# A change to a kernel

A Trainium2 kernel in Tile for eight cores. Each change is traced through the code before it is run; then its result is given, and at the end why.

## The inputs

From the reference program:

~~~python
kernel_name = 'mk_cond_resid_d2_seqx_r2_10ffca'
_drawn_inputs = setup_float32
def setup_float32(seed: int=0):
    np.random.seed(seed)
    _w = jnp.asarray
    def _rec_inputs():
        import jax
        import jax.numpy as jnp
        _rk = jax.random.key(0)
        x = -7.109e-05 + 0.9999 * jax.random.normal(jax.random.fold_in(_rk, 1), (8, 1024, 512), jnp.float32)
        _lenS = 1024 - jax.random.randint(jax.random.fold_in(_rk, 7), (8,), 0, max(1, 1024 // 4) + 1, jnp.int32)
        _lenS2 = 1024 - jax.random.randint(jax.random.fold_in(_rk, 8), (8,), 0, max(1, 1024 // 4) + 1, jnp.int32)
        cond_1024 = -0.00356592 + 0.997978 * jax.random.normal(jax.random.fold_in(_rk, 11), (8, 512), jnp.float32)
        return (x, cond_1024)
    x, cond_1024 = _rec_inputs()
    def _L0_cond_setup():
        import jax, jax.numpy as jnp
        import numpy as np
        import math
        N, T, D, H = (128, 256, 512, 512)
        key = jax.random.key(0)
        k1, k2, k3, k4 = jax.random.split(key, 4)
        x = jax.random.normal(k1, (N, T, D), dtype=jnp.float32)
        h0 = jax.random.normal(k2, (N, H), dtype=jnp.float32)
        Wx = jax.random.normal(k3, (D, H), dtype=jnp.float32) / math.sqrt(D)
        Wh = jax.random.normal(k4, (H, H), dtype=jnp.float32) / math.sqrt(H)
        b = jnp.zeros((H,), dtype=jnp.float32)
        return {'x': x, 'h0': h0, 'Wx': Wx, 'Wh': Wh, 'b': b}
    _L0_cond_all = _L0_cond_setup()
    _L0_cond_in = {k: v for k, v in _L0_cond_all.items() if k in ('Wx', 'Wh', 'b')}
    del _L0_cond_all
    def _L1_cond_setup():
        import jax, jax.numpy as jnp
        import numpy as np
        N, T, D, H = (128, 256, 512, 512)
        key = jax.random.key(0)
        k1, k2, k3, k4 = jax.random.split(key, 4)
        x = jax.random.normal(k1, (N, T, D), dtype=jnp.float32)
        h0 = jax.random.normal(k2, (N, H), dtype=jnp.float32)
        Wx = jax.random.normal(k3, (D, H), dtype=jnp.float32) / np.sqrt(D)
        Wh = jax.random.normal(k4, (H, H), dtype=jnp.float32) / np.sqrt(H)
        b = jnp.zeros((H,), dtype=jnp.float32)
        return {'x': x, 'h0': h0, 'Wx': Wx, 'Wh': Wh, 'b': b}
    _L1_cond_all = _L1_cond_setup()
    _L1_cond_in = {k: v for k, v in _L1_cond_all.items() if k in ('Wx', 'Wh', 'b')}
    del _L1_cond_all
    return {'x': x, 'cond_1024': cond_1024, 'L0_cond_Wx': _L0_cond_in['Wx'], 'L0_cond_Wh': _L0_cond_in['Wh'], 'L0_cond_b': _L0_cond_in['b'], 'L1_cond_Wx': _L1_cond_in['Wx'], 'L1_cond_Wh': _L1_cond_in['Wh'], 'L1_cond_b': _L1_cond_in['b']}
def setup_float32(seed=0):
    import zlib
    import numpy as np
    out = dict(_drawn_inputs(seed))
    spreads = {'L0_cond_b': (0.0, 0.1), 'L1_cond_b': (0.0, 0.1)}
    factors = {}
    for name, (base, spread) in spreads.items():
        noise = np.random.default_rng([zlib.crc32(name.encode()), seed]).standard_normal(out[name].shape)
        drawn = base * np.exp(spread * noise) if base else spread * noise
        out[name] = jnp.asarray(drawn.astype(out[name].dtype))
    for name, factor in factors.items():
        out[name] = (out[name] * factor).astype(out[name].dtype)
    return out
def setup_inputs():
    return {k: jnp.asarray(v).astype(jnp.bfloat16) for k, v in setup_float32(0).items()}
~~~

## The kernel

This version passes the check below.

~~~python
import concourse.bass as bass
import concourse.tile as tile
from concourse import mybir
from concourse.libnrt import PhysicalAddress, get_dma_mask_from_physical, logical_to_physical_core_id
from concourse.masks import make_identity
BF = mybir.dt.bfloat16
F32 = mybir.dt.float32
AF = mybir.ActivationFunctionType
ALU = mybir.AluOpType
ET = mybir.EngineType
T = 1024
D = 512
K = 4
L = 22
C = (T + L - 1) // L
NP = L // 2
CL = T - (C - 1) * L
WARM = (14, 13)
WARMUPS = 6
TOL = D * 2.0 ** -16
def input_shard_spec():
    return {
        "x": (("core_a", "core_b", "hbm"), None, None),
        "cond_1024": (("core_a", "core_b", "hbm"), None),
    }
def cols(j):
    return C if j < CL else C - 1
def kernel(tc, ins, outs):
    nc = tc.nc
    x = ins["x"][0]
    out = outs[0][:, :, :]
    import contextlib
    st = contextlib.ExitStack()
    with st:
        pool = st.enter_context(tc.sbuf_pool(name="sb", bufs=1))
        wpool = st.enter_context(tc.sbuf_pool(name="warm", bufs=2))
        ps_chain = st.enter_context(tc.psum_pool(name="psc", bufs=1))
        ps_xw = st.enter_context(tc.psum_pool(name="psx", bufs=2))
        ps_tr = st.enter_context(tc.psum_pool(name="pst", bufs=2))
        rows = pool.tile([2 * C, NP, D], BF, name="rows")
        xs = [rows[:, i] for i in range(NP)]
        rows1 = pool.tile([C, NP, D], BF, name="rows1")
        own = [(rows[0:C] if j % 2 == 0 else rows1[:])[:, j // 2] for j in range(L)]
        wx = [pool.tile([128, K, D], BF, name=f"wx{l}") for l in range(2)]
        wh = [pool.tile([128, K, D], BF, name=f"wh{l}") for l in range(2)]
        bT = [pool.tile([128, K], BF, name=f"b{l}") for l in range(2)]
        h0T = pool.tile([128, K], BF, name="h0T")
        def load_x(engs, i, m=1):
            n = cols(2 * i)
            for jj in range(2):
                src = bass.AP(x.tensor, x.offset + (2 * i + jj) * D, [[L * D, n], [2 * D, m], [1, D]])
                engs[jj].dma_start(out=rows[jj * C:jj * C + n, i:i + m], in_=src)
        def load_w(eng, t, name, ks=range(K)):
            src = ins[name].rearrange("(k p) h -> p k h", p=128)
            ks = list(ks)
            eng.dma_start(out=t[:, ks[0]:ks[-1] + 1], in_=src[:, ks[0]:ks[-1] + 1])
        seq = [L - WARM[0] + s for s in range(WARM[0])] + list(range(L - WARM[0]))
        pairs = []
        for j in seq:
            if j // 2 not in pairs:
                pairs.append(j // 2)
        warmer = pool.tile([128, 512], BF, name="warmer")
        ident = pool.tile([128, 128], BF, name="ident")
        ones = pool.tile([128, 128], BF, name="ones")
        nc.vector.memset(warmer[:], 0.0)
        nc.vector.memset(rows[:, CL // 2:NP], 0.0)
        nc.vector.memset(ones[:], 1.0)
        make_identity(nc, ident[:])
        load_x([nc.sync, nc.scalar], pairs[0])
        load_w(nc.sync, wx[0], "L0_cond_Wx")
        load_x([nc.sync, nc.scalar], pairs[1])
        load_w(nc.scalar, wh[0], "L0_cond_Wh")
        with nc.allow_non_contiguous_dma(reason="bias columns"):
            nc.gpsimd.dma_start(out=bT[0][:], in_=ins["L0_cond_b"].rearrange("(k p) -> p k", p=128))
            nc.gpsimd.dma_start(out=h0T[:], in_=ins["cond_1024"][0].rearrange("(k p) -> p k", p=128))
            nc.gpsimd.dma_start(out=bT[1][:], in_=ins["L1_cond_b"].rearrange("(k p) -> p k", p=128))
        for i, m in ((6, 1), (7, 1), (8, 3), (0, 4)):
            load_x([nc.sync, nc.sync], i, m)
        load_w(nc.sync, wx[1], "L1_cond_Wx")
        load_w(nc.sync, wh[1], "L1_cond_Wh")
        xT = [pool.tile([128, K, 2, C], BF, name=f"xT{i}") for i in range(NP)]
        x2T = [pool.tile([128, K, 2, C], BF, name=f"x2T{i}") for i in range(NP)]
        xw = [[pool.tile([128, K, C], F32, name=f"xw{l}_{j}") for j in range(L)] for l in range(2)]
        hT = [[pool.tile([128, K, 2, C], BF, name=f"hT{l}_{i}") for i in range(NP)] for l in range(2)]
        wend = [pool.tile([128, K, C], BF, name=f"wend{l}") for l in range(2)]
        okl = pool.tile([128, 2], F32, name="okl")
        ok_mine = pool.tile([128, 1], F32, name="ok_mine")
        ok_all = pool.tile([128, 8, 1], F32, name="ok_all")
        ok_i = pool.tile([128, 1], mybir.dt.int32, name="ok_i")
        big = pool.tile([2 * C, 7, NP, D], BF, name="big")
        chain = [[ps_chain.tile([128, K, 128], F32, name=f"ch{l}{q}")[:, :, 0:C] for q in range(2)] for l in range(2)]
        def busy(n):
            for _ in range(n):
                pw = ps_xw.tile([128, 512], F32, name="pw", tag="pxw")
                nc.tensor.matmul(pw[:], lhsT=warmer[:, :128], rhs=warmer[:], start=True, stop=True)
        pts = {}
        def transposes(i, half):
            if half == 0:
                pts[i] = ps_tr.tile([128, K, 2 * C], BF, name="ptr", tag="pt")
            pt = pts[i]
            for m in (2 * half, 2 * half + 1):
                nc.tensor.transpose(pt[:, m, :], xs[i][:, m * 128:(m + 1) * 128], ident[0:2 * C, 0:2 * C])
            if half == 1:
                nc.vector.tensor_copy(xT[i][:].rearrange("p k j c -> p k (j c)"), pt[:])
        def xw_unit(l, j, direct=None):
            src = (xT if l == 0 else x2T)[j // 2]
            p = ps_xw.tile([128, K, 128], F32, name="pxw", tag="pxw")
            for m in range(K):
                for k in range(K):
                    nc.tensor.matmul(p[:, m, 0:C], lhsT=wx[l][:, k, m * 128:(m + 1) * 128],
                                     rhs=src[:, k, j % 2], start=(k == 0), stop=(k == K - 1))
            if direct is not None:
                nc.vector.tensor_tensor(out=chain[l][direct % 2][:, :, 1:C], in0=p[:, :, 0:C - 1],
                                        in1=bT[l][:].unsqueeze(2).to_broadcast([128, K, C - 1]), op=ALU.add)
            nc.vector.tensor_tensor(out=xw[l][j][:], in0=p[:, :, 0:C],
                                    in1=bT[l][:].unsqueeze(2).to_broadcast([128, K, C]), op=ALU.add)
        def add_out(j):
            i, jj = j // 2, j % 2
            nc.vector.tensor_tensor(out=x2T[i][:, :, jj], in0=x2T[i][:, :, jj], in1=hT[1][i][:, :, jj], op=ALU.add)
        def evac_out(j, p):
            h = D // 2
            nc.vector.tensor_copy(own[j][:, 0:h], p[:, 0:h])
            nc.scalar.activation(own[j][:, h:D], p[:, h:D], AF.Copy)
        def out_rows_unit(j):
            p = ps_tr.tile([128, D], BF, name="pout", tag="pt")[0:C]
            for m in range(K):
                nc.tensor.transpose(p[:, m * 128:(m + 1) * 128], x2T[j // 2][:, m, j % 2], ident[:])
            evac_out(j, p)
        def out_first():
            p = ps_tr.tile([128, D], F32, name="pfirst", tag="pt")[0:C]
            for t, start in ((x2T, True), (hT[1], False)):
                for m in range(K):
                    nc.tensor.matmul(p[:, m * 128:(m + 1) * 128], lhsT=t[0][:, m, 0], rhs=ident[:],
                                     start=start and m == 0, stop=not start and m == K - 1, skip_group_check=True)
            evac_out(0, p)
        state = {}
        def seed(l, s):
            W = WARM[l]
            q = s % 2
            if s < W:
                j = L - W + s
                nc.vector.tensor_copy(chain[l][q][:, :, 1:C], xw[l][j][:, :, 0:C - 1])
            else:
                nc.vector.tensor_copy(chain[l][q], xw[l][s - W][:])
        def step(l, s):
            W = WARM[l]
            q = s % 2
            warm = s < W
            lo = 1 if warm else 0
            if warm:
                dst = wend[l] if s == W - 1 else wpool.tile([128, K, C], BF, name=f"hw{l}", tag=f"hw{l}")
                dap = dst[:, :, lo:C]
                nxt = lambda k, a: dst[:, k, a:C]
            else:
                j = s - W
                dst = hT[l][j // 2]
                dap = dst[:, :, j % 2, :]
                nxt = lambda k, a: dst[:, k, j % 2, a:C]
            if s == 0:
                nc.scalar.activation(dap, xw[l][L - W][:, :, 0:C - 1], AF.Tanh)
            else:
                prev = state[l]
                for m in range(K):
                    for k in range(K):
                        nc.tensor.matmul(chain[l][q][:, m, lo:C], lhsT=wh[l][:, k, m * 128:(m + 1) * 128],
                                         rhs=prev(k, lo), start=False, stop=(k == K - 1), skip_group_check=True)
                nc.scalar.activation(dap, chain[l][q][:, :, lo:C], AF.Tanh)
            state[l] = nxt
        def check_layer(l):
            d = pool.tile([128, K, C - 1], F32, name=f"d{l}")
            d2 = pool.tile([128, K, C - 1], BF, name=f"dd{l}")
            eng = nc.gpsimd if l == 0 else nc.vector
            eng.tensor_tensor(out=d[:], in0=hT[l][NP - 1][:, :, 1, 0:C - 1], in1=wend[l][:, :, 1:C], op=ALU.subtract)
            eng.tensor_tensor(out=d2[:], in0=d[:], in1=d[:], op=ALU.mult)
            p = ps_tr.tile([128, C - 1], F32, name="pchk", tag="pt")
            for k in range(K):
                nc.tensor.matmul(p[:], lhsT=ones[:], rhs=d2[:, k], start=(k == 0), stop=(k == K - 1))
            le = pool.tile([128, C - 1], F32, name=f"le{l}")
            nc.vector.tensor_scalar(le[:], p[:], TOL, None, op0=ALU.is_le)
            nc.vector.tensor_reduce(out=okl[:, l:l + 1], in_=le[:], axis=mybir.AxisListType.X, op=ALU.min)
        def pos(l, s):
            return L - WARM[l] + s if s < WARM[l] else s - WARM[l]
        def add_x2(j):
            i, jj = j // 2, j % 2
            nc.vector.tensor_tensor(out=x2T[i][:, :, jj], in0=xT[i][:, :, jj], in1=hT[0][i][:, :, jj], op=ALU.add)
        S1, S2 = WARM[0] + L, WARM[1] + L
        first2 = L - WARM[1]
        with tc.manual_schedule(engines={ET.PE, ET.Activation, ET.DVE}):
            busy(WARMUPS)
            transposes(pairs[0], 0)
            transposes(pairs[0], 1)
            for l in range(2):
                for q in range(2):
                    nc.tensor.matmul(chain[l][q], lhsT=warmer[:, :128], start=True, stop=True, skip_group_check=True,
                                     rhs=warmer[:, :K * C].rearrange("p (a b) -> p a b", a=K))
            busy(1)
            xw_unit(0, seq[0])
            step(0, 0)
            transposes(pairs[1], 0)
            transposes(pairs[1], 1)
            xw_unit(0, seq[1], direct=1)
            xw_unit(0, seq[2], direct=2)
            s2 = 0
            backlog = 0
            for s in range(1, S1):
                j = s - WARM[0]
                step(0, s)
                if s == 1:
                    transposes(pairs[2], 0)
                    transposes(pairs[2], 1)
                if s + 2 < L:
                    xw_unit(0, seq[s + 2])
                if j - 1 >= first2:
                    xw_unit(1, j - 1)
                elif s + 2 >= L:
                    xw_unit(1, backlog)
                    backlog += 1
                if j >= 0:
                    add_x2(j)
                if j - 1 > first2:
                    seed(1, j - 1 - first2)
                if s + 2 < S1:
                    seed(0, s + 2)
                if s == 2:
                    transposes(pairs[3], 0)
                    transposes(pairs[3], 1)
                elif s > 2 and (s + 5) // 2 < NP:
                    transposes(pairs[(s + 5) // 2], 1 - s % 2)
                if s == 4:
                    for l in range(2):
                        nc.vector.tensor_copy(wend[l][:, :, 0:1], h0T[:].unsqueeze(2))
                if j - 2 >= first2:
                    step(1, s2)
                    s2 += 1
            xw_unit(1, L - 1)
            step(1, s2)
            seed(1, s2 + 1)
            seed(1, s2 + 2)
            xw_unit(1, backlog)
            backlog += 1
            check_layer(0)
            for s in range(s2 + 1, S2):
                j = s - WARM[1]
                step(1, s)
                if j == 0:
                    out_first()
                elif j >= 2:
                    out_rows_unit(j - 1)
                if backlog < first2 and (j < 0 or j >= 4):
                    xw_unit(1, backlog)
                    backlog += 1
                if j >= 1:
                    add_out(j)
                if s + 2 < S2:
                    seed(1, s + 2)
            out_rows_unit(L - 1)
            check_layer(1)
            nc.vector.tensor_tensor(out=ok_mine[:], in0=okl[:, 0:1], in1=okl[:, 1:2], op=ALU.min)
        def out_rows(j, r):
            return bass.AP(out.tensor, out.offset + (r[0] * T + j) * D, [[L * D, cols(j)], [T * D, len(r)], [1, D]])
        def out_own(i, m, jj):
            return bass.AP(out.tensor, out.offset + (2 * i + jj) * D, [[L * D, cols(2 * i)], [2 * D, m], [1, D]])
        with tc.collective(replica_groups=[list(range(8))], shared_outs=[big[:], ok_all[:]], sems=L + 1) as cc:
            for arm in tc.SwitchCoreId([ET.Pool, ET.SP], n=512):
                rank = arm.logical % 8
                if rank == 0:
                    cc.wait_entry_barrier(synchronizes=[big[:]])
                    inc = 0
                    for r in range(1, 8):
                        src = logical_to_physical_core_id(arm.logical + r, arm.node_id_4)
                        mask = get_dma_mask_from_physical(src, arm.pa.phys)
                        inc += bin(mask).count("1")
                    def send_own(i0, m, jj):
                        n = cols(2 * i0)
                        nc.sync.dma_start(out=out_own(i0, m, jj), in_=(rows1 if jj else rows)[0:n, i0:i0 + m])
                    groups = {5: (1, 2), 11: (3, 3), 15: (6, 2), 19: (8, 2)}
                    for j in range(L):
                        if j < 2 or j >= L - 2:
                            send_own(j // 2, 1, j % 2)
                        p0 = (j % 2) * C
                        src = big[p0:p0 + C, :, j // 2, :]
                        cc.wait_inc(cc.sems[j], inc, acquire=[src])
                        nc.sync.dma_start(out=out_rows(j, range(1, 8)), in_=src[0:cols(j)])
                        if j in groups:
                            for jj in range(2):
                                send_own(*groups[j], jj)
                else:
                    dst = logical_to_physical_core_id(arm.logical - rank, arm.node_id_4)
                    pa = PhysicalAddress.from_phys(dst, arm.node_id_4)
                    mask = get_dma_mask_from_physical(arm.pa.phys, dst)
                    for j in range(L):
                        p0 = (j % 2) * C
                        cc.remote_dma(big[p0:p0 + C, rank - 1, j // 2, :], own[j], remote_sem=cc.sems[j], pid=pa.pnc,
                                      routing_id=pa.rid, dma_engine_mask=mask)
            inc = cc.remote_dma_broadcast_einops(ok_all[:], ok_mine[:], remote_sem=cc.sems[L], repeat="R p f -> S p R f")
            cc.wait_inc(cc.sems[L], inc, acquire=[ok_all[:]])
        okm = pool.tile([128, 1], F32, name="okm")
        nc.vector.tensor_reduce(out=okm[:], in_=ok_all[:, :, 0], axis=mybir.AxisListType.X, op=ALU.min)
        nc.vector.tensor_copy(ok_i[:], okm[:])
        ok = nc.values_load(ok_i[0:1, 0:1], min_val=0, max_val=1)
        with tc.If(ok == 0):
            hb = [pool.tile([128, K], BF, name=f"hb{n}") for n in range(2)]
            pre = pool.tile([128, K], F32, name="pre")
            fb = big[0:C, 0, 0:8, :]
            for l in range(2):
                if l == 1:
                    for j in range(L):
                        add_x2(j)
                        xw_unit(1, j)
                nc.vector.tensor_copy(hb[0][:], h0T[:])
                with tc.For_i(0, C, 1) as c:
                    for j in range(L):
                        p = ps_tr.tile([128, K], F32, name="pseq", tag="pt")
                        for m in range(K):
                            for k in range(K):
                                nc.tensor.matmul(p[:, m:m + 1], lhsT=wh[l][:, k, m * 128:(m + 1) * 128],
                                                 rhs=hb[j % 2][:, k:k + 1], start=(k == 0), stop=(k == K - 1))
                        nc.vector.tensor_tensor(out=pre[:].unsqueeze(2), in0=p[:].unsqueeze(2),
                                                in1=xw[l][j][:, :, bass.ds(c, 1)], op=ALU.add)
                        nc.scalar.activation(hb[1 - j % 2][:], pre[:], AF.Tanh)
                        nc.vector.tensor_copy(hT[l][j // 2][:, :, j % 2, bass.ds(c, 1)], hb[1 - j % 2][:].unsqueeze(2))
            for j in range(L):
                add_out(j)
                out_rows_unit(j)
                with tc.collective(replica_groups=[list(range(8))], shared_outs=[fb], sems=1) as cf:
                    inc = cf.remote_dma_broadcast_einops(fb, own[j], remote_sem=cf.sems[0], repeat="R p f -> S p R f")
                    cf.wait_inc(cf.sems[0], inc, acquire=[fb])
                nc.sync.dma_start(out=out_rows(j, range(8)), in_=fb[0:cols(j)])
~~~

## The check

Each version is built for the chip and then run in the instruction-level simulator with its race detector on. The run must end, and the outputs must be finite and agree with the reference within bounds. A version can fail by a data race, a semaphore race, a deadlock, NaN or inf, wrong values, a read of memory that it has not written, or a refusal by the build. The simulator fills memory that was never written with NaN and refuses most reads of bytes that still belong to an earlier tile. Tile gives a tile its slot at its first write; tiles of one tag take their slots in the order in which the code first writes them, while other ready work may be reordered; a deadlock over slots is found when the kernel is built. The race detector takes semaphore waits and drains, with what follows from them, as order. Queue order serves between TensorE's matmuls and transposes, except in the row-tile case below; on another engine it does not order a compute instruction's write after an earlier compute instruction's read, whatever the distance. It also counts as data races, when nothing orders them, two engines on one PSUM bank and 32-partition quadrant, reads included; two matmuls from different row tiles of one tiling mode into one bank and quadrant; and two Pool instructions in which different Q7 cores both read or both write the same 16 partitions, the cores being counted from each operand's start partition. A wait on an engine's compute instruction covers its earlier compute instructions. Most reads of SBUF or PSUM bytes last written under another tensor's name are refused, padding included.

## Change 1, to the kernel above

~~~diff
--- before.py
+++ after.py
@@ -63,21 +63,23 @@
         ident = pool.tile([128, 128], BF, name="ident")
         ones = pool.tile([128, 128], BF, name="ones")
         nc.vector.memset(warmer[:], 0.0)
-        nc.vector.memset(rows[:, CL // 2:NP], 0.0)
+        for i in [p for p in pairs if cols(2 * p) < C]:
+            nc.vector.memset(rows[:, i], 0.0)
         nc.vector.memset(ones[:], 1.0)
         make_identity(nc, ident[:])
-        load_x([nc.sync, nc.scalar], pairs[0])
-        load_w(nc.sync, wx[0], "L0_cond_Wx")
-        load_x([nc.sync, nc.scalar], pairs[1])
-        load_w(nc.scalar, wh[0], "L0_cond_Wh")
+        with tc.manual_schedule(engines={ET.SP, ET.Activation}):
+            load_x([nc.sync, nc.scalar], pairs[0])
+            load_w(nc.sync, wx[0], "L0_cond_Wx")
+            load_x([nc.sync, nc.scalar], pairs[1])
+            load_w(nc.scalar, wh[0], "L0_cond_Wh")
+            for i, m in ((6, 1), (7, 1), (8, 3), (0, 4)):
+                load_x([nc.sync, nc.sync], i, m)
+            load_w(nc.sync, wx[1], "L1_cond_Wx")
+            load_w(nc.sync, wh[1], "L1_cond_Wh")
         with nc.allow_non_contiguous_dma(reason="bias columns"):
             nc.gpsimd.dma_start(out=bT[0][:], in_=ins["L0_cond_b"].rearrange("(k p) -> p k", p=128))
             nc.gpsimd.dma_start(out=h0T[:], in_=ins["cond_1024"][0].rearrange("(k p) -> p k", p=128))
             nc.gpsimd.dma_start(out=bT[1][:], in_=ins["L1_cond_b"].rearrange("(k p) -> p k", p=128))
-        for i, m in ((6, 1), (7, 1), (8, 3), (0, 4)):
-            load_x([nc.sync, nc.sync], i, m)
-        load_w(nc.sync, wx[1], "L1_cond_Wx")
-        load_w(nc.sync, wh[1], "L1_cond_Wh")
         xT = [pool.tile([128, K, 2, C], BF, name=f"xT{i}") for i in range(NP)]
         x2T = [pool.tile([128, K, 2, C], BF, name=f"x2T{i}") for i in range(NP)]
         xw = [[pool.tile([128, K, C], F32, name=f"xw{l}_{j}") for j in range(L)] for l in range(2)]
@@ -117,22 +119,18 @@
         def add_out(j):
             i, jj = j // 2, j % 2
             nc.vector.tensor_tensor(out=x2T[i][:, :, jj], in0=x2T[i][:, :, jj], in1=hT[1][i][:, :, jj], op=ALU.add)
-        def evac_out(j, p):
-            h = D // 2
-            nc.vector.tensor_copy(own[j][:, 0:h], p[:, 0:h])
-            nc.scalar.activation(own[j][:, h:D], p[:, h:D], AF.Copy)
         def out_rows_unit(j):
             p = ps_tr.tile([128, D], BF, name="pout", tag="pt")[0:C]
             for m in range(K):
                 nc.tensor.transpose(p[:, m * 128:(m + 1) * 128], x2T[j // 2][:, m, j % 2], ident[:])
-            evac_out(j, p)
+            nc.vector.tensor_copy(own[j], p)
         def out_first():
             p = ps_tr.tile([128, D], F32, name="pfirst", tag="pt")[0:C]
             for t, start in ((x2T, True), (hT[1], False)):
                 for m in range(K):
                     nc.tensor.matmul(p[:, m * 128:(m + 1) * 128], lhsT=t[0][:, m, 0], rhs=ident[:],
                                      start=start and m == 0, stop=not start and m == K - 1, skip_group_check=True)
-            evac_out(0, p)
+            nc.vector.tensor_copy(own[0], p)
         state = {}
         def seed(l, s):
             W = WARM[l]
@@ -205,11 +203,11 @@
             for s in range(1, S1):
                 j = s - WARM[0]
                 step(0, s)
+                if s + 2 < L:
+                    xw_unit(0, seq[s + 2])
                 if s == 1:
                     transposes(pairs[2], 0)
                     transposes(pairs[2], 1)
-                if s + 2 < L:
-                    xw_unit(0, seq[s + 2])
                 if j - 1 >= first2:
                     xw_unit(1, j - 1)
                 elif s + 2 >= L:
@@ -246,13 +244,13 @@
                     out_first()
                 elif j >= 2:
                     out_rows_unit(j - 1)
-                if backlog < first2 and (j < 0 or j >= 4):
-                    xw_unit(1, backlog)
-                    backlog += 1
                 if j >= 1:
                     add_out(j)
                 if s + 2 < S2:
                     seed(1, s + 2)
+                if backlog < first2 and (j < 0 or j >= 3):
+                    xw_unit(1, backlog)
+                    backlog += 1
             out_rows_unit(L - 1)
             check_layer(1)
             nc.vector.tensor_tensor(out=ok_mine[:], in0=okl[:, 0:1], in1=okl[:, 1:2], op=ALU.min)
@@ -302,27 +300,28 @@
             hb = [pool.tile([128, K], BF, name=f"hb{n}") for n in range(2)]
             pre = pool.tile([128, K], F32, name="pre")
             fb = big[0:C, 0, 0:8, :]
-            for l in range(2):
-                if l == 1:
-                    for j in range(L):
-                        add_x2(j)
-                        xw_unit(1, j)
-                nc.vector.tensor_copy(hb[0][:], h0T[:])
-                with tc.For_i(0, C, 1) as c:
-                    for j in range(L):
-                        p = ps_tr.tile([128, K], F32, name="pseq", tag="pt")
-                        for m in range(K):
-                            for k in range(K):
-                                nc.tensor.matmul(p[:, m:m + 1], lhsT=wh[l][:, k, m * 128:(m + 1) * 128],
-                                                 rhs=hb[j % 2][:, k:k + 1], start=(k == 0), stop=(k == K - 1))
-                        nc.vector.tensor_tensor(out=pre[:].unsqueeze(2), in0=p[:].unsqueeze(2),
-                                                in1=xw[l][j][:, :, bass.ds(c, 1)], op=ALU.add)
-                        nc.scalar.activation(hb[1 - j % 2][:], pre[:], AF.Tanh)
-                        nc.vector.tensor_copy(hT[l][j // 2][:, :, j % 2, bass.ds(c, 1)], hb[1 - j % 2][:].unsqueeze(2))
-            for j in range(L):
-                add_out(j)
-                out_rows_unit(j)
-                with tc.collective(replica_groups=[list(range(8))], shared_outs=[fb], sems=1) as cf:
-                    inc = cf.remote_dma_broadcast_einops(fb, own[j], remote_sem=cf.sems[0], repeat="R p f -> S p R f")
-                    cf.wait_inc(cf.sems[0], inc, acquire=[fb])
-                nc.sync.dma_start(out=out_rows(j, range(8)), in_=fb[0:cols(j)])
+            with tc.For_i(0, 1, 1) as _:
+                for l in range(2):
+                    if l == 1:
+                        for j in range(L):
+                            add_x2(j)
+                            xw_unit(1, j)
+                    nc.vector.tensor_copy(hb[0][:], h0T[:])
+                    with tc.For_i(0, C, 1) as c:
+                        for j in range(L):
+                            p = ps_tr.tile([128, K], F32, name="pseq", tag="pt")
+                            for m in range(K):
+                                for k in range(K):
+                                    nc.tensor.matmul(p[:, m:m + 1], lhsT=wh[l][:, k, m * 128:(m + 1) * 128],
+                                                     rhs=hb[j % 2][:, k:k + 1], start=(k == 0), stop=(k == K - 1))
+                            nc.vector.tensor_tensor(out=pre[:].unsqueeze(2), in0=p[:].unsqueeze(2),
+                                                    in1=xw[l][j][:, :, bass.ds(c, 1)], op=ALU.add)
+                            nc.scalar.activation(hb[1 - j % 2][:], pre[:], AF.Tanh)
+                            nc.vector.tensor_copy(hT[l][j // 2][:, :, j % 2, bass.ds(c, 1)], hb[1 - j % 2][:].unsqueeze(2))
+                for j in range(L):
+                    add_out(j)
+                    out_rows_unit(j)
+                    with tc.collective(replica_groups=[list(range(8))], shared_outs=[fb], sems=1) as cf:
+                        inc = cf.remote_dma_broadcast_einops(fb, own[j], remote_sem=cf.sems[0], repeat="R p f -> S p R f")
+                        cf.wait_inc(cf.sems[0], inc, acquire=[fb])
+                    nc.sync.dma_start(out=out_rows(j, range(8)), in_=fb[0:cols(j)])
~~~

### Trace

1. The hunks in the diff's order.
 - Memset: `rows[:, CL // 2:NP]` in one write becomes one write per pair with `cols(2 * p) < C`; buffer `rows`.
 - Loads: the SP and Activation loads move into `tc.manual_schedule(engines={ET.SP, ET.Activation})`, and the last loads now precede the gpsimd bias loads; buffers `rows`, `wx`, `wh`.
 - `evac_out` goes; one VectorE copy per output row block; buffers `own[j]`, tag `pt`.
 - First loop: `xw_unit(0, seq[s + 2])` now precedes the `s == 1` transposes of `pairs[2]`; tags `pxw`, `pt`, buffer `xT`.
 - Second loop: the backlog `xw_unit(1, backlog)` moves behind `add_out` and `seed`, and its gate is `j >= 3`; tag `pxw`, `xw[1]`.
 - Fallback: the body is wrapped in `tc.For_i(0, 1, 1)`, collectives included.

2. Constants. C = (1024+21)//22 = 47. CL = 1024 − 46·22 = 12. NP = 11. `cols(j)` is 47 for j < 12, else 46. The old memset covers pairs 6 to 10. The new list takes p with 2p ≥ 12, so p = 6..10.
 `seq` begins at 22 − 14 = 8: 8..21, then 0..7. So `pairs` = [4,5,6,7,8,9,10,0,1,2,3]. The list gives 6,7,8,9,10, the same bytes over all 94 partitions. Row 46 and row 93 of those pairs, which the loads leave out, are still written. `pairs` is defined above the memset. This closes on coverage.

3. Loads into memset bytes. `load_x` for i = 6 writes `rows[0:46, 6:7]` and `rows[47:93, 6:7]` after the memset in program order. The memset runs on VectorE, outside any manual block. Does a manual schedule drop the cross-engine wait? The language's manual block in the passing code already holds PE, Activation and DVE instructions with cross-engine dependences and no explicit semaphores, so dependences are still tracked. The DMA waits for its memset; with m = 3, the load of pairs 8..10 waits for three.

4. Can the SP or Activation queue order deadlock? SP order: x pair 4 (jj 0), wx0, x pair 5 (jj 0), both halves of pairs 6, 7, 8..10, 0..3, wx1, wh1. Activation order: pair 4 (jj 1), pair 5 (jj 1), wh0. None has a data dependence on anything but the VectorE memsets, and the memsets wait on nothing. The block ends before the second `manual_schedule` opens; the two are in sequence, not nested. In the second block Activation runs tanh after its loads, as code order already has it. No cycle forms.
 The gpsimd bias loads follow in code order on a different queue with separate tiles.

5. The first-loop move. Before it, at s = 0, `transposes(pairs[1], ...)`, then `xw_unit(0, seq[1])` = 9 and `seq[2]` = 10 are issued. Pair of j = 9 is 4; pair of j = 10 is 5. At s = 1 the new order runs `xw_unit(0, seq[3])`, and seq[3] = 11, pair 11 // 2 = 5. `pairs[1]` = 5, so `xT[5]` was written before the loop.
 Then `transposes(pairs[2])` = pair 6. At s = 2, `seq[4]` = 12, pair 6: written at s = 1. At s = 2 later, pairs[3] = 7 is transposed. At s = 3, seq[5] = 13, pair 6. At s = 4, seq[6] = 14, pair 7: transposed at s = 2.

6. Later trips are unchanged in order: for s > 2 the transposes already came after the unit. At s = 3, (3+5)//2 = 4, half 1 − 1 = 0; at s = 4, 9//2 = 4, half 1: pairs[4] = 8 finishes at s = 4. seq[8] = 16, pair 8, is used at s = 6. The last: (s+5)//2 = 10 at s = 15, 16; pairs[10] = 3 is used by seq[20] = 6 at s = 18. Every read follows its writer.

7. Slots at s = 1. `pxw` is a two-slot ring, filled by PE and emptied by VectorE. Code order in both queues: unit for 11, then the transposes of pair 6 and its copy. PE at the unit needs the slot used two allocations before, for seq[1], emptied by VectorE earlier. The `pt` tile for pair 6 needs the slot of pair 4, copied out before. The VectorE queue meets the copies in the order PE fills them. No wait points forward.
 Does the VectorE `seed(0, 3)` at s = 1 read `xw[0][11]`? s + 2 = 3 < 14, j = 8 + 3 = 11, written by this unit earlier in the same trip. Sound.

8. The evacuation. `own[j]` is [47, 512] bf16 on partitions 0..46 and `p` is [0:47] of a `pt` tile. In `out_rows_unit` p is bf16, 1 KiB; the transpose writes it in bf16 from bf16. In `out_first` p is fp32, 512 columns = 2 KiB, one bank. A VectorE copy from PSUM to SBUF with a cast is legal. `own[j]` for even j is `rows[0:C][:, j // 2]`; the earlier reader is the PE transpose through `xs`, ordered by tracked dependences.
 The whole row is now written by one engine: 0..511, where two halves wrote before. No bank is shared between Activation and VectorE any more, which removes a pairing. `evac_out` has no remaining caller: `out_rows_unit` and `out_first` were its only two.

9. Second loop: where does s2 stand? first2 = 22 − 13 = 9. S1 = 36. In the first loop j runs to 21; j − 2 ≥ 9 means j = 11..21, 11 calls, so s2 = 11 on exit. Then `step(1, 11)`; `seed(1, 12)`, `seed(1, 13)`. `xw_unit(1, j−1)` for j = 10..21 gives 9..20, and `xw_unit(1, 21)` follows.
 Backlog in the first loop: `elif s + 2 >= L` means s ≥ 20 with j − 1 < 9, j = s − 14 ≤ 9, so s = 20..23: four units, 0..3. At s = 20, j = 6, unit 0 reads `x2T[0]`, written by `add_x2(0)` at j = 0. Then one more after the loop: unit 4. Backlog = 5.

10. The second loop runs s = 12..34, j = −1..21. `seed(1, s + 2)` reads `xw[1][s + 2 − 13]` = `xw[1][j + 2]`. Remaining units 5,6,7,8 (backlog < 9).
 s = 12, j = −1: seed(1, 14) reads xw 1; then the unit writes 5, backlog 6. s = 13, j = 0: seed reads 2, no unit. j = 1: reads 3. j = 2: reads 4. j = 3: seed reads 5, written at j = −1; then the unit writes 6 (gate j ≥ 3). j = 4: seed reads 6, written at j = 3; unit 7. j = 5: reads 7, written at j = 4; unit 8. j = 6: reads 8; backlog 9, stop. j = 7: reads 9, from the first loop.
 With the seed ahead of the unit, j ≥ 4 would have read 6 unwritten at j = 4; the gate moved to 3 covers exactly this.

11. Which x2T does a late unit read, and has `add_out` altered it? Unit 6 reads `x2T[3][:, :, 0]` at j = 3; `add_out(3)` ran on x2T[1]. Unit 7 at j = 4 reads x2T[3], jj = 1; `add_out(4)` is x2T[2]. Unit 8 at j = 5 reads x2T[4], add_out(5) is x2T[2]. Unit 5 at j = −1: no `add_out` yet. All index above j, so the values are intact.

12. Seeds against chain banks. `seed(1, s + 2)` writes `chain[1][q]` with q = s % 2, the bank `step(1, s)` used, read by its tanh. Order is PE, Activation, then VectorE by tracked dependence; unchanged. PE meets the unit matmuls after the `out_rows_unit` transposes in the same trip, VectorE empties them in order.

13. `pt` and `pxw` at the end: `check_layer(1)` uses `pt` after `out_rows_unit(21)`. Each is read once by VectorE in queue order. No slot cycle.

14. Fallback loop. `tc.For_i(0, 1, 1)` runs one trip. Inside it: `add_x2`, `xw_unit`, an inner `For_i`, `ps_tr` tiles, then 22 `tc.collective` blocks. Does a collective inside a dynamic loop build? It already sat inside `tc.If`, with the same members. The Trainium skill does not say whether a loop may hold one; the printed lines show no refusal.
 The loop index `_` is unused, tiles `hb`, `pre` are allocated outside. Trip one writes `hb[0]` before it is read. L = 22 is even, so hb[0] holds the state at each new c.

15. Does the fallback run? `ok` is 1 when both layer checks pass; on these inputs the speculative path is the one the passing code relies on, and arithmetic feeding the check is unchanged. Even if it ran, one trip equals the former body. Semaphores: the extra back edge resets them after a full barrier, and the remote semaphore `cf.sems[0]` is per collective, each waited in full before the block ends.

16. Send side: remote DMAs read `own[j]`, last written now only by VectorE; the dependence is tracked. `rows1` row 46 for j ≥ 12 is written by the copy over all 47 rows, and `rows` likewise, so the 47-row sends read written bytes.

17. Weighing. The riskiest new access is `seed(1, s + 2)` reading `xw[1][6]` at j = 4 ahead of that trip's unit; `(j < 0 or j >= 3)` closes it with one trip to spare. The remaining doubt is the builder's handling of collectives under the outer `For_i` and the first manual block, neither of which the printed lines show to fail. The forecast is a pass.

Verdict before the run: it passes the check (chance of passing: 80 in 100).

### Result

The version passed the check.

## Why change 1 passed

A near version read memory that it had not written, or went out of bounds:

~~~text
concourse.bass_interp.WorkerFailure: Worker process crashed during simulation: 1 (exit code 1), 2 (exit code 1), 3 (exit code 1), 4 (exit code 1), 5 (exit code 1), 6 (exit code 1), 7 (exit code 1), 8 (exit code 1)
Worker 1 raised RuntimeError: Attempt to read data for sbuf tensor xw1_6_204 (id: 68) accessed memory that's uninitialized
(The other workers' errors are in this exception's `raised`, and on stderr.)
~~~

From that version to this one (the hunks that bear on the fault; one other is left out):

~~~diff
--- before.py
+++ after.py
@@ -249,5 +249,5 @@
                 if s + 2 < S2:
                     seed(1, s + 2)
-                if backlog < first2 and (j < 0 or j >= 4):
+                if backlog < first2 and (j < 0 or j >= 3):
                     xw_unit(1, backlog)
                     backlog += 1
~~~

The riskiest spot is the second loop, where `seed(1, s + 2)` now stands before `xw_unit(1, backlog)`. With WARM[1] = 13 and j = s − 13, the seed reads `xw[1][j + 2]`. On entry backlog is 5. Unit 5 is issued at j = −1; with `j >= 3` units 6, 7 and 8 follow at j = 3, 4 and 5. The seed reads 6, 7 and 8 at j = 4, 5 and 6, each one trip after its unit.

In the near version the unit also follows the seed, but the gate is `j >= 4`. Unit 6 is then issued at j = 4, behind the seed that reads `xw[1][6]` in that same trip. The message names `xw1_6_204` as uninitialized: that tile, at its first read. The first kernel also had `j >= 4`; there the unit stood before the seed within the trip, and that order protected it.

The deciding rule comes from the check and the message: a VectorE copy that reads an SBUF tile which the version has not written, as `seed` does here, fails. Code order settles it, since no earlier instruction in the near version writes tile 6. The fallback at `ok == 0` is not shown to have run.

On a chip. No chip run of this version is shown, and a pass in the simulator leaves that open.

The trace in hindsight. The forecast was right. Step 10 decided it: it ran backlog and seed indices trip by trip and predicted the read of tile 6 at j = 4.

False: step 8, "No bank is shared between Activation and VectorE any more": `seed` writes the `chain` banks on VectorE and `step` reads them on Activation; it holds for the `pt` and `pxw` banks. Step 15, "each waited in full before the block ends": `cf.wait_inc` only declares the count, and later accesses of `fb` wait. Step 17, "with one trip to spare": the gate one trip later fails, so none is spare.

Steps 14 and 15 rested on unprinted builder behaviour and on a guess that `ok` is 1. The result settles that the build accepts the loop around the collectives, not the fallback's values.

To carry over. When a producer issued on a gate is moved behind its consumer in the same loop trip, tabulate each produced index against the trip that first reads it; where both fall in the same trip, the producer must be issued earlier, as here by a gate that opens a trip earlier.
